# A change to a kernel

A Trainium2 kernel in raw Bass. Each change is traced through the code before it is run; then its result is given, and at the end why.

## The inputs

From the reference program:

~~~python
kernel_name = 'mk_gnn_resnorm_d1_gnn_r32_787cc8'
~~~

The reference program's inputs, by name, type and shape:

~~~text
x: float32 [3125, 128]
src: int32 [103125]
dst: int32 [103125]
edge_type_16: int32 [103125]
edge_weight: float32 [103125]
L0_gnn_W_rel: float32 [3, 16, 128, 128]
L0_gnn_b_rel: float32 [3, 128]
L0_gnn_W_loop: float32 [3, 128, 128]
L0_gnn_W_gat: float32 [3, 128, 128]
L0_gnn_attn_l: float32 [3, 4, 32]
L0_gnn_attn_r: float32 [3, 4, 32]
L0_gnn_b_gat: float32 [3, 128]
L0_gnn_W_fuse: float32 [256, 128]
L0_gnn_b_fuse: float32 [128]
L0_gnn_W_gate: float32 [129, 128]
L0_gnn_b_gate: float32 [128]
~~~

## The kernel

This version passes the check below. Parts that the changes do not touch are left out, as marked.

~~~python
import itertools
from contextlib import ExitStack
import concourse.bass as bass
from concourse import mybir
ALU = mybir.AluOpType
ACT = mybir.ActivationFunctionType
AX = mybir.AxisListType
F32 = mybir.dt.float32
BF16 = mybir.dt.bfloat16
I32 = mybir.dt.int32
U32 = mybir.dt.uint32
P = 128
PAIR = 16
# ... lines 14 to 19 stand in the diff
EPS = 1e-5
def gnn_kernel(nc, x, src, dst, etype, eweight, W_rel, b_rel, W_loop, W_gat, attn_l, attn_r, b_gat,
               W_fuse, b_fuse, W_gate, b_gate, out):
    N, D = x.shape
    E = src.shape[0]
    L, R = W_rel.shape[0], W_rel.shape[1]
    H, DH = attn_l.shape[1], attn_l.shape[2]
    assert D == P and H * DH == D
    T = -(-N // P)
    NP_ = T * P
    EP = 125
    EC = E // EP
    assert EP * EC == E
    ROW = 2 * D + H
    NULL = NP_ * R
# ... lines 35 to 41 stand in the diff
    ZW = D + H + H + D
    HB = 25
    assert EC % (3 * HB) == 0 and T % 2 == 1
    RC = R // 4
    assert RC * D == 512
    LO = 64
    HI = NP_ // LO
    CLS = P
# ... lines 50 to 55 stand in the diff
    assert ROUNDS % 2 == 1 and T % 2 == 1 and T > ROUNDS + 10
    assert HI == 2 * T and T <= HB
    with ExitStack() as ctx:
        def sb(name, shape, dt=F32):
            return ctx.enter_context(nc.sbuf_tensor(name, shape, dt))
        def ps(name, shape):
            return ctx.enter_context(nc.psum_tensor(name, shape, F32))
        def sem(name):
            return ctx.enter_context(nc.semaphore(name))
# ... lines 65 to 75 stand in the diff
        lower = sb("lower", [P, P])
        lo_to_node = [[sb(f"lo_to_node{c}{o}", [P, P]) for o in range(2)] for c in range(2)]
# ... lines 78 to 87 stand in the diff
        attn_tmp = sb("attn_tmp", [P, D])
        wfuse = sb("wfuse", [P, 2, D])
        wgate = sb("wgate", [P, D])
        brel = sb("brel", [P, L])
# ... lines 92 to 99 left out
        meta = sb("meta", [P, T + 1, META])
        hT = [sb(f"hT{i}", [P, P]) for i in range(2)]
        rows = [sb(f"rows{i}", [P, R, ROW]) for i in range(2)]
        degree = sb("degree", [P, T])
        before = sb("before", [P, T])
# ... lines 105 to 121 left out
        tile_slots_f = sb("tile_slots_f", [T, 1])
        tile_slots = sb("tile_slots", [1, T], I32)
        FLAT = 17 * ROW
        late = sb("late", [P, 2 * FLAT])
# ... lines 126 to 139 left out
                 for j in range(3)]
        oh_cls = scratch[:, 0:CLS * T // 2].bitcast(BF16).rearrange("p (v t) -> p v t", t=T)
# ... lines 142 to 149 stand in the diff
        sort_key = sb("sort_key", [EP, 1], U32)
        sort_val = sb("sort_val", [EP, 1], I32)
# ... lines 152 to 163 left out
        slots = {b: home.rearrange("p (k f) -> p k f", f=ROW) for b, home in homes.items()}
# ... lines 165 to 167 left out
        def weighted(b, lo, hi):
            return slots[b][:, lo:hi, D:ROW].rearrange("p k (h e) -> p k h e", e=EX)
        def logits_of(b, lo, hi):
            return slots[b][:, lo:hi, D + DH:ROW:EX]
        stage_head = sb("stage_head", [P, PAIR], U32)
# ... lines 173 to 178 stand in the diff
        blk_start_u = sb("blk_start_u", [P, 1], U32)
        blk_f = sb("blk_f", [P, 2, ELL])
        er_cur = sb("er_cur", [P, 1, H])
        raw = sb("raw", [P, 17, H])
        leaky = sb("leaky", [P, 17, H])
# ... lines 184 to 193 left out
        hgT = sb("hgT", [P, P])
# ... lines 195 to 201 stand in the diff
        nv = sb("newton", [P, 2])
        nv_i = sb("newton_i", [P, 1], I32)
# ... lines 204 to 206 left out
        ps_cnt = ps("ps_cnt", [P, 512])
# ... lines 208 to 233 left out
        s_saved = [sem(f"rows{i}_saved") for i in range(2)]
# ... lines 235 to 264 left out
        s_slots_f = sem("slots_by_tile_ready")
        s_slots_ps = sem("slots_by_tile_in_one_row")
        s_slots = sem("tile_slots_ready")
        s_ell = [sem(f"ell_of_tiles_{t0}_to_{t1 - 1}_gathered") for t0, t1 in ELL_CHUNKS]
        s_ell_ok = sem("ell_ready")
        s_stored = sem("rows_stored")
# ... lines 271 to 280 left out
        s_head = sem("first_pair_staged")
        s_mid = sem("middle_staged")
        s_tail = sem("tail_staged")
        s_staged = sem("hub_indices_staged")
        s_blk = sem("block_step")
        s_landed = {b: sem(f"slots_{b}_landed") for b in ("H", "M1", "T", "M2")}
# ... lines 287 to 289 left out
        s_raw = sem("raw_logits_ready")
        s_leaky = sem("leaky_ready")
# ... lines 292 to 308 left out
        s_norm = sem("norm_step")
# ... lines 310 to 315 stand in the diff
            return ap.rearrange("p (f o) -> p f o", o=1).to_broadcast([ap.shape[0], ap.shape[1], n])
        def counter(eng, name, value):
            reg = eng.alloc_register(name)
            eng.reg_mov(reg, value)
            return reg
        def load_slots(eng, t):
            n = eng.value_load(tile_slots[0:1, bass.ds(t, 1)], min_val=PAIR, max_val=E)
            pairs = eng.alloc_register(f"pairs_{nc.next_id()}")
            in_first = eng.alloc_register(f"in_first_{nc.next_id()}")
# ... lines 325 to 331 left out
        def hub_blocks(eng, pairs):
# ... lines 333 to 336 left out
            eng.reg_sub(blocks, pairs, 1)
            eng.reg_alu(blocks, blocks, (BLOCK // PAIR).bit_length() - 1, ALU.logical_shift_right)
            def groups_of_block():
                eng.reg_alu(now, left, BLOCK // PAIR, ALU.min)
# ... lines 341 to 346 stand in the diff
            sp.dma_start(dst_i[:], dst.rearrange("(p c) -> p c", p=EP)).then_inc(s_dload, 16)
            for l in range(L):
                sp.dma_start(wz[:, l, 0:D + H].rearrange("p (h e) -> p h e", e=EX)[:, :, 0:DH],
                             W_gat[l].rearrange("d (h c) -> d h c", h=H)).then_inc(s_wload, 16)
            sp.dma_start(wz[:, :, D + 2 * H:ZW], W_loop.rearrange("l d o -> d l o")).then_inc(s_wload, 16)
# ... lines 352 to 362 left out
            sp.dma_start(src_i[:], src.rearrange("(p c) -> p c", p=EP)).then_inc(s_eload, 16)
            sp.dma_start(typ_i[:], etype.rearrange("(p c) -> p c", p=EP)).then_inc(s_eload, 16)
            sp.dma_start(dst_next[0:EP - 1, :], dst[1:1 + (EP - 1) * EC].rearrange("(p c) -> p c", p=EP - 1)
                         ).then_inc(s_eload, 16)
            sp.dma_start(dst_next[EP - 1:EP, 0:EC - 1],
                         dst[(EP - 1) * EC + 1:E].rearrange("(p c) -> p c", p=1)).then_inc(s_eload, 16)
            sp.dma_start(dst_next[EP - 1:EP, EC - 1:EC],
                         dst[E - 1:E].rearrange("(p c) -> p c", p=1)).then_inc(s_eload, 16)
            sp.dma_start(ew[:], eweight.rearrange("(p c) -> p c", p=EP)).then_inc(s_ewload, 16)
            load_x(ROUNDS, T - 1, s_xload[1])
            sp.wait_ge(s_const, 2)
            sp.dma_start(meta_nat[0:N - (T - 1) * P, T - 1, M_X:M_ELL], x[(T - 1) * P:N, :]).then_inc(s_xload[2], 16)
            n_rows = counter(sp, "sp_rows", 2)
            def save_rows(t, k):
                to = table[0][bass.ds(t * (P * R), P * R), :].rearrange("(p r) f -> p (r f)", r=R)
                sp.wait_ge(s_rows, n_rows)
                sp.reg_add(n_rows, n_rows, 1)
                sp.dma_start(to, rows[k][:].rearrange("p r f -> p (r f)")).then_inc(s_saved[k], 16)
            with sp.Fori(0, T // 2) as i:
                save_rows(2 * i, 0)
                save_rows(2 * i + 1, 1)
            save_rows(T - 1, 0)
# ... lines 385 to 390 stand in the diff
            g.memset(meta_nat[:, T - 1, :], 0.0).then_inc(s_const, 1)
            g.memset(ones[:], 1.0).then_inc(s_const, 1)
            pool.wait_ge(s_const, 2)
            g.affine_select(out=ident[:], in_=ones[:], pattern=[[-1, P]], compare_op=ALU.is_equal, fill=0.0,
                            base=0, channel_multiplier=1).then_inc(s_const, 1)
            g.affine_select(out=upper[:], in_=ones[:], pattern=[[1, P]], compare_op=ALU.is_gt, fill=0.0,
                            base=0, channel_multiplier=-1).then_inc(s_const, 1)
            g.affine_select(out=lower[:], in_=ones[:], pattern=[[-1, P]], compare_op=ALU.is_gt, fill=0.0,
                            base=0, channel_multiplier=1).then_inc(s_const, 1)
            for c in range(2):
                for o in range(2):
                    g.affine_select(out=lo_to_node[c][o][:], in_=ones[:], pattern=[[-2, P]], compare_op=ALU.is_equal,
# ... lines 403 to 409 stand in the diff
            g.memset(null_row[:], 0.0).then_inc(s_const, 1)
            pool.wait_ge(s_const, CONSTS - 3)
            g.memset(null_row[:, D + DH:ROW:EX], NEG).then_inc(s_const, 1)
            g.iota(meta_nat[:, :, M_ID], [[P, T]], base=0, channel_multiplier=1,
                   allow_small_or_imprecise_dtypes=True).then_inc(s_const, 1)
            g.memset(meta_nat[:, 0:T - 1, 3], 0.0).then_inc(s_const, 1)
# ... lines 416 to 422 stand in the diff
                           ).then_inc(s_edge_saved, 16)
            pool.dma_start(wfuse[:], W_fuse.rearrange("(k d) o -> d k o", k=2)).then_inc(s_bload, 16)
            pool.dma_start(wgate[:], W_gate[0:D, :]).then_inc(s_bload, 16)
            for l in range(L):
# ... lines 427 to 438 left out
            with pool.If(bad > 0):
# ... lines 440 to 445 left out
                pool.dma_start(edge_rows_raw[:].rearrange("(p c) o -> p (c o)", p=EP),
                               edge_rows[0:E, :].rearrange("(p c) o -> p (c o)", p=EP)).then_inc(s_copy, 16)
# ... lines 448 to 450 left out
                with pool.Fori(0, EC) as c:
                    at = c * EP
                    pool.dma_start(sort_key[:], edge_cells[bass.ds(at, EP), :].bitcast(U32)).then_inc(s_sort_ld, 16)
                    pool.dma_start(sort_val[:], edge_rows_raw[bass.ds(at, EP), :]).then_inc(s_sort_ld, 16)
                    pool.dma_start(sort_keys[:], edge_cells[bass.ds(at, EP), :].bitcast(U32).rearrange("c o -> o c")
                                   .to_broadcast([EP, EP])).then_inc(s_sort_ld, 16)
# ... lines 457 to 509 left out
            at = counter(pool, "pool_at", 0)
# ... lines 511 to 531 left out
            def hub_indices(stage, K):
                pool.reg_add(at_now, at, 0)
                here = pool.snap(at_now, min_val=0, max_val=ELL - K)
                g.tensor_copy(stage.bitcast(I32), ell_hub[:, bass.ds(here, K)]).then_inc(s_staged, 1)
# ... lines 536 to 538 left out
            def next_block(t, first):
                def done():
                    pool.wait_ge(s_blk, n_blk)
                    pool.reg_add(n_blk, n_blk, 1)
                with pool.If(first):
                    g.tensor_copy(blk_start[:], meta[:, bass.ds(t, 1), M_START]).then_inc(s_blk, 1)
                    done()
                    g.tensor_copy(blk_left[:], meta[:, bass.ds(t, 1), M_CNT]).then_inc(s_blk, 1)
                    done()
                g.tensor_scalar(blk_start[:], blk_start[:], float(BLOCK), float(E), ALU.add, ALU.min
                                ).then_inc(s_blk, 1)
                done()
                g.tensor_scalar(blk_left[:], blk_left[:], -float(BLOCK), None, ALU.add).then_inc(s_blk, 1)
                done()
                g.tensor_copy(blk_start_u[:], blk_start[:]).then_inc(s_blk, 1)
                done()
                pool.indirect_dma_start(
                    out=ell_hub[:], out_offset=None, in_=edge_rows[:],
                    in_offset=bass.IndirectOffsetOnAxis(ap=blk_start_u[:], axis=0)).then_inc(s_blk_ld, 16)
                pool.wait_ge(s_blk_ld, 16)
                pool.wait_ge(s_acc, n_group)
                pool.wait_ge(s_stored, n_stored_pool)
                with pool.If(first):
                    pool.inc_swdge_sem([s_landed["M2"], s_blk_ld], [16 * PAIR, 16], mode="sub")
# ... lines 563 to 569 stand in the diff
                g.tensor_tensor(blk_f[:, 0], blk_f[:, 0], blk_f[:, 1], ALU.mult).then_inc(s_blk, 1)
                done()
                g.tensor_scalar(ell_hub[:], blk_f[:, 0], float(NULL), None, ALU.add).then_inc(s_blk, 1)
                done()
            def store_tile(l, nth=None):
# ... lines 575 to 582 left out
                pool.indirect_dma_start(
                    out=table[(l + 1) % 2][0:NP_ * R, :].rearrange("(n r) f -> n (r f)", r=R),
                    out_offset=bass.IndirectOffsetOnAxis(ap=stage_id[:], axis=0),
                    in_=rows[0][:].rearrange("p r f -> p (r f)"), in_offset=None).then_inc(s_stored, 16)
                pool.reg_add(n_stored_pool, n_stored_pool, 16)
            def store_result(t):
                pool.wait_ge(s_yo, t + 1)
                pool.indirect_dma_start(
                    out=out, out_offset=bass.IndirectOffsetOnAxis(ap=id_u[:, t:t + 1], axis=0),
                    in_=yo[:, t, :], in_offset=None, bounds_check=N - 1, oob_is_err=False).then_inc(s_out, 16)
            def tile(l, t):
                n, pairs, in_first = load_slots(pool, t)
                pool.wait_ge(s_head, n_tile)
                free("H")
                gather(l, "H", stage_head)
                if l < L - 1:
                    with pool.If(t > 1):
                        store_tile(l)
                with pool.If(in_first > 1):
                    pool.wait_ge(s_mid, n_tile)
                    free("M1")
                    gather(l, "M1", stage_mid[:, 0:PAIR])
                    with pool.If(in_first > 2):
                        free("M2")
                        gather(l, "M2", stage_mid[:, PAIR:2 * PAIR])
                        with pool.If(in_first > 3):
                            free("M1")
                            gather(l, "M1", stage_mid[:, 2 * PAIR:3 * PAIR])
                pool.wait_ge(s_tail, n_tile)
                pool.reg_add(n_tile, n_tile, 1)
                with pool.If(pairs > BLOCK // PAIR):
                    blocks, groups_of_block = hub_blocks(pool, pairs)
                    with pool.Fori(0, blocks) as b:
                        next_block(t, b < 1)
                        pool.reg_mov(at, 0)
                        with pool.Fori(0, groups_of_block()):
                            free("M2")
                            hub_indices(stage_hub[:], PAIR)
                            gather(l, "M2", stage_hub)
                    hub_indices(stage_tail[:], PAIR - 1)
                with pool.If(bits(pool, n, PAIR - 1) > 0):
                    free("T")
                    gather_tail(l, n, PAIR // 2)
# ... lines 626 to 640 left out
        def _(act):
# ... lines 642 to 676 left out
            for t in range(T):
# ... lines 678 to 680 left out
                s.activation(meta[:, t, M_ER:META], ps_er[t % 2], ACT.Copy).then_inc(s_er, 1)
            n_g = counter(act, "act_group", 1)
            n_e = counter(act, "act_epi", 1)
            def group():
                act.wait_ge(s_logit, n_g)
                s.activation(wgt[:, :, :, 0], logit[:], ACT.Exp).then_inc(s_wgt, 1)
                act.reg_add(n_g, n_g, 1)
# ... lines 688 to 703 left out
            def next_rows(l, t):
                if l < L - 1:
                    act.wait_ge(s_stored, n_stored)
# ... lines 707 to 711 left out
                    s.activation(meta[:, bass.ds(t, 1), M_ER:META],
                                 ps_z[:, D + H:ZW].rearrange("p (o f) -> p o f", o=1), ACT.Copy).then_inc(s_rows, 1)
# ... lines 714 to 720 stand in the diff
                groups = act.snap(n_groups, min_val=1, max_val=E // PAIR + 1)
                group()
                if not first:
# ... lines 724 to 736 stand in the diff
                        group()
                if first:
                    act.wait_ge(s_merge_logit, l + 1)
                    s.activation(wgt[:, 0:2, :, 0], logit[:, 0:2], ACT.Exp).then_inc(s_merge_wgt, 1)
            act.wait_ge(s_bload, 16 * (5 + 3 * L))
            act.wait_ge(s_slots, 1)
# ... lines 743 to 754 stand in the diff
                next_rows(l, T - 1)
        @block.tensor
        def _(pe):
# ... lines 758 to 763 left out
            def transpose_x(t, k):
                if t in X_PIECES[1:]:
                    pe.wait_ge(s_xload[X_PIECES.index(t) - 1], 16)
                pe.transpose(mix[k], meta_nat[:, t, M_X:M_ELL], ident[:]).then_inc(s_xT_ps, 1)
# ... lines 768 to 786 left out
            for j in range(3):
                pe.sem_inc(s_oh_used[j], 1)
# ... lines 789 to 837 left out
            pe.matmul(ps_cnt[:, 128:128 + T], ones[:], before[:], start=False, stop=True).then_inc(s_start_ps, 1)
# ... lines 839 to 847 left out
            for c in range(-(-T // 4)):
                tiles = range(4 * c, min(4 * c + 4, T))
                place = (ps_place, ps_cnt)[c % 2][:, 0:len(tiles) * CLS].rearrange("p (t v) -> p t v", v=CLS)
# ... lines 851 to 862 left out
            pe.transpose(ps_cnt[0:T, 0:P], most[:], ident[:]).then_inc(s_most_ps, 1)
            next_tile()
            pe.wait_ge(s_slots_f, 1)
            pe.transpose(ps_cnt[0:1, 128:128 + T], tile_slots_f[:], ident[0:T, 0:T]).then_inc(s_slots_ps, 1)
            for t in range(next(tile), T):
                natural_tile(t, t % 2, next_x=t < T - 1)
            def transpose_ranked(t, k):
                pe.transpose(mix[k], meta[:, t, M_X:M_ELL], ident[:]).then_inc(s_xT_ps, 1)
            pe.wait_ge(s_meta_first, 16)
# ... lines 872 to 877 stand in the diff
                pe.reg_add(n_hT[k], n_hT[k], 1)
# ... lines 879 to 884 left out
            pe.wait_ge(s_bload, 16 * (5 + 3 * L))
            pe.wait_ge(s_slots, 1)
            n_e = counter(pe, "pe_epi", 1)
            n_e0 = counter(pe, "pe_epi0", 1)
            def transpose_sums(l):
                pe.wait_ge(s_h2, n_h)
                pe.transpose(mix[0], hr[:], ident[:])
                pe.transpose(mix[1], hg[:].rearrange("p h c -> p (h c)"), ident[:]).then_inc(s_T_ps, 1)
# ... lines 893 to 920 left out
            def tile(l):
                transpose_sums(l)
                pe.reg_add(n_h, n_h, 1)
                fuse(l)
                gate(l)
                next_table(l)
# ... lines 927 to 930 left out
        def _(dve):
            v = nc.vector
            done = 0
            def step(ins):
                nonlocal done
                done += 1
                ins.then_inc(s_v, 1)
                dve.wait_ge(s_v, done)
# ... lines 939 to 950 left out
            def onehots(batch, j):
                dve.wait_ge(s_oh_used[j], n)
                at = batch * HB
# ... lines 954 to 990 left out
            v.scalar_tensor_tensor(src_i[:], src_i[:], float(R), typ_i[:], ALU.mult, ALU.add).then_inc(s_edge_rows, 1)
            step(v.tensor_tensor(dst_next[:], dst_i[:], dst_next[:], ALU.is_gt))
            v.tensor_reduce(unsorted_f[0:EP, :], dst_next[:], AX.X, ALU.add).then_inc(s_uns_in, 1)
            dve.wait_ge(s_ewload, 16)
            v.tensor_reduce(wsum[0:EP, 0:1], ew[:], AX.X, ALU.add).then_inc(s_tws, 1)
            count_rounds(ROUNDS // 2, ROUNDS)
            dve.wait_ge(s_hist, 1)
            v.tensor_copy(counts[:].rearrange("p v c -> p (v c)"), ps_cnt[:, 0:2 * HI]).then_inc(s_cnt, 1)
# ... lines 999 to 1008 left out
            v.tensor_scalar(unsorted_i[:], ps_cnt[0:1, 256:257], 1.0, None, ALU.min).then_inc(s_uns, 1)
            step(v.tensor_copy(starts[:], ps_cnt[:, 128:128 + T]))
            v.tensor_copy(start_u[:], starts[:]).then_inc(s_start, 1)
            step(v.tensor_scalar(tw_mean[:], ps_cnt[:, 260:261], 1.0 / E, None, ALU.mult))
            v.tensor_tensor(oh_cls, bc(cls[:], CLS), values[:, :, 0:T], ALU.is_equal).then_inc(s_cls, 1)
            step(v.tensor_scalar(half_i[:], degree[:], 1.0, None, ALU.add))
            step(v.tensor_scalar(half_i[:], half_i[:], 1, None, ALU.logical_shift_right))
# ... lines 1016 to 1022 stand in the diff
                                 ).then_inc(s_cls_cum, 1)
            dve.wait_ge(s_above_ps, 1)
            step(v.tensor_copy(cls_above[:], ps_place[:, 128:129]))
# ... lines 1026 to 1028 left out
            def diagonals(c):
                tiles = chunks[c]
                v.tensor_tensor(diag[c % 2][:, 0:len(tiles)], bc(ident[:], len(tiles)),
                                bc_last(cls_base[:, tiles[0]:tiles[-1] + 1], CLS), ALU.mult).then_inc(s_diag, 1)
            diagonals(0)
            diagonals(1)
            for c, tiles in enumerate(chunks):
                dve.wait_ge(s_place_ps, c + 1)
                place = (ps_place, ps_cnt)[c % 2][:, 0:len(tiles) * CLS].rearrange("p (t v) -> p t v", v=CLS)
# ... lines 1038 to 1051 left out
            dve.wait_ge(s_bload, 16 * (5 + 3 * L))
            step(v.tensor_scalar(gate_bias[:], bgate[:, 1:2], tw_mean[:], bgate[:, 0:1], ALU.mult, ALU.add))
            v.tensor_scalar(gate_bias[:], gate_bias[:], 0.5, None, ALU.mult).then_inc(s_gbias, 1)
# ... lines 1055 to 1093 left out
            step(v.tensor_copy(rank_tile[:], in_tile_u[:]))
            step(v.tensor_tensor(in_tile, bc(rank_tile[:], T), bc_last(iota_slot[:, 0:T], T), ALU.is_equal))
# ... lines 1096 to 1103 stand in the diff
            dve.wait_ge(s_slots_ps, 1)
# ... lines 1105 to 1111 stand in the diff
            v.tensor_tensor(blk_start_u[SPLIT:P, :], first[:, M_START:M_START + 1], first[:, M_HALF:M_HALF + 1], ALU.add
                            ).then_inc(s_half_start, 1)
            v.tensor_tensor(second[:, M_START:M_START + 1], first[:, M_START:M_START + 1],
                            first[:, M_HALF:M_HALF + 1], ALU.add)
# ... lines 1116 to 1136 stand in the diff
            n_lowered = counter(dve, "v_lowered", 1)
            n_norm = counter(dve, "v_norm", 1)
# ... lines 1139 to 1141 left out
            tail_lands = counter(dve, "v_tail_lands", 0)
            meta_flat = meta[:].rearrange("p t f -> p (t f)")
# ... lines 1144 to 1153 stand in the diff
                v.memset(logits_of("T", 1, slots_of_tail + 1), LEAST)
            def stage_this_tail(t, in_tail, in_first):
                with dve.If(in_tail > HALF):
# ... lines 1157 to 1176 stand in the diff
                dve.wait_ge(s_peak, n_g)
                v.tensor_tensor(logit[:, lo:K + 1], leaky[:, lo:K + 1], peak[:].to_broadcast([P, K + 1 - lo, H]),
# ... lines 1179 to 1185 stand in the diff
                v.tensor_reduce(acc[:, 0:D], messages(b, lo, K + 1).rearrange("p k d -> p d k"), AX.X, ALU.add
                                ).then_inc(s_part, 1)
                if meanwhile:
                    meanwhile()
                dve.wait_ge(s_keep, n_g)
                dve.wait_ge(s_wgt, n_g)
                v.tensor_tensor(weighted(b, lo, K + 1), weighted(b, lo, K + 1),
                                wgt[:, lo:K + 1].to_broadcast([P, K + 1 - lo, H, EX]), ALU.mult).then_inc(s_product, 1)
                dve.wait_ge(s_part, n_g)
                dve.wait_ge(s_product, n_g)
                v.tensor_reduce(acc[:, D:ROW], slots[b][:, lo:K + 1, D:ROW].rearrange("p k f -> p f k"), AX.X, ALU.add
                                ).then_inc(s_acc, 1)
                dve.reg_add(n_g, n_g, 1)
            n_c = counter(dve, "v_carried", 1)
            def start_tile(l, t):
                if l == 0:
                    dve.wait_ge(s_er, n_t)
                v.tensor_copy(er_cur[:], meta[:, bass.ds(t, 1), M_ER:M_LOOP]).then_inc(s_tile, 1)
# ... lines 1204 to 1237 left out
            def epilogue(l, t):
# ... lines 1239 to 1244 left out
                elif l == L - 1:
# ... lines 1246 to 1250 left out
                    v.tensor_scalar(yo[:, bass.ds(t, 1)].rearrange("p o f -> p (o f)"), y[:], mv[:, 0:1], nv[:, 0:1],
                                    ALU.subtract, ALU.mult).then_inc(s_yo, 1)
                else:
                    dve.wait_ge(s_T, n_T)
                if l < L - 1:
                    dve.reg_add(n_T, n_T, 1)
                    dve.wait_ge(s_stored, n_stored)
                    dve.reg_add(n_stored, n_stored, 16)
                    v.tensor_copy(stage_id[:].bitcast(I32), id_u[:, bass.ds(t, 1)].bitcast(I32)).then_inc(s_id, 1)
# ... lines 1260 to 1274 left out
            def tile(l, t, first=False):
                n, pairs, in_first = load_slots(dve, t)
# ... lines 1277 to 1283 stand in the diff
                with dve.If(in_first > 1):
                    group("M1")
                    with dve.If(in_first > 2):
                        group("M2")
                        with dve.If(in_first > 3):
                            group("M1")
                            with dve.If(pairs > BLOCK // PAIR):
                                blocks, groups_of_block = hub_blocks(dve, pairs)
                                dve.reg_mov(lower_by, 16 * PAIR)
                                with dve.Fori(0, blocks):
                                    dve.wait_ge(s_lowered, n_lowered)
                                    dve.reg_add(n_lowered, n_lowered, 1)
                                    dve.reg_sub(low, n_land["M2"], lower_by)
                                    dve.reg_alu(n_land["M2"], low, 16 * PAIR, ALU.max)
                                    dve.reg_mov(lower_by, 16 * BLOCK)
                                    with dve.Fori(0, groups_of_block()):
                                        group("M2")
                stage_next_mid(t)
                with dve.If(in_tail > 0):
                    dve.wait_ge(s_tail, n_t)
                    dve.reg_alu(tail_lands, n, PAIR - 1, ALU.bitwise_and)
                    dve.reg_alu(tail_lands, tail_lands, 16, ALU.mult)
                    dve.reg_add(n_land["T"], n_land["T"], tail_lands)
                    with dve.If(in_tail > HALF):
                        group("T", K=PAIR - 1)
                    with dve.Else():
                        group("T", K=HALF)
                if first:
                    merge_halves(l)
                end_tile(t)
# ... lines 1314 to 1341 left out
~~~

## The check

Each version is built for the chip and then run in the instruction-level simulator with its race detector on. The run must end, and the outputs must be finite and agree with the reference within bounds. A version can fail by a data race, a semaphore race, a deadlock, NaN or inf, wrong values, a read of memory that it has not written, or a refusal by the build. The simulator fills memory that was never written with NaN and refuses most reads of bytes that still belong to an earlier tile.

## Change 1, to the kernel above

~~~diff
--- before.py
+++ after.py
@@ -14,6 +14,7 @@
 HALF = 8
 BLOCK = 64
 ELL = BLOCK + PAIR
+LIST = ELL + 2
 NEG = -1.0e30
 LEAST = -1.0e37
 SLOPE = 0.2
@@ -35,7 +36,8 @@
     EX = DH + 1
     M_START, M_CNT, M_ID, M_HALF, M_X = 0, 1, 2, 3, 4
     M_ELL = M_X + D
-    SCATTERED = M_ELL + ELL
+    M_LIST = M_ELL + 1
+    SCATTERED = M_ELL + LIST
     M_ER = SCATTERED
     M_LOOP = M_ER + H
     META = M_LOOP + D
@@ -50,6 +52,10 @@
     SPLIT = P // 2
     assert N + SPLIT <= NP_
     CONSTS = 17
+    BY_SP = 80
+    BY_ACT = P - BY_SP
+    LOADED = 16
+    assert BY_SP % LOADED == 0 and BY_ACT % LOADED == 0
     ROUNDS = EC // (3 * HB)
     HISTORY = 5
     X_PIECES = (0, 2, ROUNDS, T - 1)
@@ -65,11 +71,12 @@
         def dram(name, shape, dt=F32):
             return nc.dram_tensor(name, shape, dt).ap()
         table = [dram(f"table{i}", [NP_ * R + 1, ROW]) for i in range(2)]
-        edge_rows = dram("edge_rows", [E + ELL, 1], I32)
+        edge_rows = dram("edge_rows", [E + LIST, 1], I32)
         edge_rows_raw = dram("edge_rows_raw", [E, 1], I32)
         edge_cells = dram("edge_cells", [E, 1], I32)
         cursors = dram("cursors", [NP_, 1])
         meta_ranked = dram("meta_ranked", [NP_, SCATTERED])
+        lone_rows = dram("lone_rows", [T, P], I32)
         ident = sb("ident", [P, P])
         ones = sb("ones", [P, P])
         upper = sb("upper", [P, P])
@@ -78,10 +85,10 @@
         upper_bf = sb("upper_bf", [P, P], BF16)
         lo_pairs = sb("lo_pairs", [P, LO, 2], BF16)
         iota_row = sb("iota_row", [P, P], BF16)
-        iota_slot = sb("iota_slot", [P, ELL])
+        iota_slot = sb("iota_slot", [P, LIST])
         null_row = sb("null_row", [P, ROW])
         zeros_bf = sb("zeros_bf", [P, P], BF16)
-        tail_idx = sb("tail_idx", [P, ELL], I32)
+        tail_idx = sb("tail_idx", [P, LIST], I32)
         wrel = sb("wrel", [P, L, R * D])
         wz = sb("wz", [P, L, ZW])
         attn = sb("attn", [P, 2, L, D])
@@ -142,8 +149,8 @@
         diag, picked = ([scratch[:, CLS * T // 2 + (2 * i + j) * 512:][:, 0:512].rearrange("p (t v) -> p t v", t=4)
                          for j in range(2)] for i in range(2))
         assert CLS * T // 2 + 4 * 512 <= 3 * W
-        ell_valid = late[:, 6 * EC:6 * EC + T * ELL // 2].bitcast(BF16).rearrange("p (t j) -> p t j", t=T)
-        assert T * ELL // 2 <= 2 * EC
+        ell_valid = late[:, 6 * EC:6 * EC + T * LIST // 2].bitcast(BF16).rearrange("p (t j) -> p t j", t=T)
+        assert T * LIST % 2 == 0 and T * LIST // 2 <= 2 * EC
         in_tile = scratch[:, 0:T * T].rearrange("p (v t) -> p v t", t=T)
         ELL_CHUNKS = ((0, 9), (9, 17), (17, T))
         ell_int = meta_nat[:, :, M_ELL:SCATTERED].bitcast(I32)
@@ -173,6 +180,11 @@
         stage_mid = sb("stage_mid", [P, BLOCK - PAIR], U32)
         stage_tail = sb("stage_tail", [P, PAIR - 1], U32)
         stage_hub = sb("stage_hub", [P, PAIR], U32)
+        lone = sb("lone", [P, T])
+        lone_at = sb("lone_at", [T, P], I32)
+        lone_sp = sb("lone_sp", [1, 2 * BY_SP], I32)
+        lone_act = sb("lone_act", [1, 2 * BY_ACT], I32)
+        lone_row = sb("lone_row", [P, 2 * ROW])
         stage_id = sb("stage_id", [P, 1], U32)
         blk_start = sb("blk_start", [P, 1])
         blk_left = sb("blk_left", [P, 1])
@@ -195,7 +207,8 @@
         hc = sb("hc", [P, P])
         th = sb("th", [P, P])
         y = sb("y", [P, D])
-        yo = sb("yo", [P, T, D])
+        yo = wrel[:].rearrange("p l f -> p (l f)")[:, 0:T * D].rearrange("p (t d) -> p t d", d=D)
+        assert T * D <= (L - 1) * R * D
         stats = sb("stats", [P, 6])
         mv = sb("mv", [P, 2])
         ve = sb("ve", [P, 1])
@@ -310,6 +323,15 @@
         s_gated = sem("gating_step")
         s_yo = sem("normed_ready")
         s_out = sem("output_saved")
+        s_lone = sem("lone_edges_picked")
+        s_lone_ps = sem("lone_edges_transposed")
+        s_lone_at = sem("places_of_lone_rows_ready")
+        s_lone_saved = sem("places_of_lone_rows_saved")
+        s_at_sp = sem("places_loaded_for_sync")
+        s_at_act = sem("places_loaded_for_scalar")
+        s_lone_sp = sem("lone_rows_fetched_by_sync")
+        s_lone_act = sem("lone_rows_fetched_by_scalar")
+        s_taken = sem("lone_rows_taken")
         def bc(ap, n):
             return ap.rearrange("p (o f) -> p o f", o=1).to_broadcast([ap.shape[0], n, ap.shape[1]])
         def bc_last(ap, n):
@@ -341,6 +363,13 @@
                 eng.reg_sub(left, left, now)
                 return eng.snap(now, min_val=1, max_val=BLOCK // PAIR)
             return eng.snap(blocks, min_val=1, max_val=E // BLOCK), groups_of_block
+        table_flat = [table[i].rearrange("(o n) f -> o (n f)", o=1) for i in range(2)]
+        def fetch_lone(eng, l, parity, places, at, lanes, landed, regs):
+            eng.reg_load(regs, places[0:1, at:at + len(regs)])
+            for reg, p in zip(regs, lanes):
+                place = eng.snap(reg, min_val=0, max_val=NULL * ROW)
+                eng.dma_start(lone_row[p:p + 1, bass.ds(parity, ROW)], table_flat[l % 2][:, bass.ds(place, ROW)]
+                              ).then_inc(landed, 16)
         block = ctx.enter_context(nc.Block())
         @block.sync
         def _(sp):
@@ -385,6 +414,32 @@
             by_rank = meta_ranked[:].rearrange("(t p) f -> p t f", p=P)
             sp.wait_ge(s_scatter, 16 * T)
             sp.dma_start(meta[:, 2:T, 0:SCATTERED], by_rank[:, 2:T, :]).then_inc(s_meta, 16)
+            sp.wait_ge(s_lone_at, 1)
+            sp.dma_start(lone_rows, lone_at[:]).then_inc(s_lone_saved, 16)
+            sp.wait_ge(s_lone_saved, 16)
+            regs = [sp.alloc_register(f"sp_place{i}") for i in range(LOADED)]
+            n_at = counter(sp, "sp_at", 16)
+            n_taken = counter(sp, "sp_taken", 1)
+            lone_all = lone_rows.rearrange("(o t) p -> o (t p)", o=1)
+            def lone_tile(l, t, k):
+                sp.dma_start(lone_sp[:, k * BY_SP:(k + 1) * BY_SP], lone_all[:, bass.ds(t * P, BY_SP)]
+                             ).then_inc(s_at_sp, 16)
+                sp.wait_ge(s_taken, n_taken)
+                sp.wait_ge(s_at_sp, n_at)
+                sp.reg_add(n_at, n_at, 16)
+                sp.reg_add(n_taken, n_taken, 1)
+                for c in range(0, BY_SP, LOADED):
+                    fetch_lone(sp, l, k * ROW, lone_sp, k * BY_SP + c, range(c, c + LOADED), s_lone_sp, regs)
+            for k in range(2):
+                sp.wait_ge(s_saved[k], 16 * (T // 2 + 2 - k))
+            sp.wait_ge(s_stored, 16)
+            sp.wait_ge(s_out, 16)
+            for l in range(L):
+                if l:
+                    sp.wait_ge(s_stored, 16 * (1 + l * T))
+                with sp.Fori(0, T // 2) as i:
+                    lone_tile(l, 2 * i + 1, 1)
+                    lone_tile(l, 2 * i + 2, 0)
         @block.gpsimd
         def _(pool):
             g = nc.gpsimd
@@ -403,7 +458,7 @@
                                     fill=0.0, base=2 * LO * o - c, channel_multiplier=1).then_inc(s_const, 1)
             g.iota(iota_row[:], [[1, P]], base=0, channel_multiplier=0,
                    allow_small_or_imprecise_dtypes=True).then_inc(s_const, 1)
-            g.iota(iota_slot[:], [[1, ELL]], base=0, channel_multiplier=0,
+            g.iota(iota_slot[:], [[1, LIST]], base=0, channel_multiplier=0,
                    allow_small_or_imprecise_dtypes=True).then_inc(s_const, 1)
             g.memset(zeros_bf[:], 0.0).then_inc(s_const, 1)
             g.memset(tail_idx[:], 0).then_inc(s_const, 1)
@@ -416,7 +471,7 @@
             pool.wait_ge(s_const, CONSTS)
             pool.dma_start(table[0][NULL:NULL + 1, :], null_row[0:1, :]).then_inc(s_stored, 16)
             pool.dma_start(table[1][NULL:NULL + 1, :], null_row[0:1, :]).then_inc(s_out, 16)
-            pool.dma_start(edge_rows[E:E + ELL, :].rearrange("(o c) k -> o (c k)", o=1), tail_idx[0:1, :]
+            pool.dma_start(edge_rows[E:E + LIST, :].rearrange("(o c) k -> o (c k)", o=1), tail_idx[0:1, :]
                            ).then_inc(s_edge_saved, 16)
             pool.wait_ge(s_edge_rows, 1)
             pool.dma_start(edge_rows[0:E, :].rearrange("(p c) o -> p (c o)", p=EP), src_i[:]
@@ -563,7 +618,7 @@
                 with pool.Else():
                     pool.inc_swdge_sem([s_landed["M2"], s_blk_ld], [16 * BLOCK, 16], mode="sub")
                 pool.sem_inc(s_lowered, 1)
-                g.tensor_scalar(blk_f[:, 0], iota_slot[:], blk_left[:], None, ALU.is_lt).then_inc(s_blk, 1)
+                g.tensor_scalar(blk_f[:, 0], iota_slot[:, 0:ELL], blk_left[:], None, ALU.is_lt).then_inc(s_blk, 1)
                 done()
                 g.tensor_scalar(blk_f[:, 1], ell_hub[:], -float(NULL), None, ALU.add).then_inc(s_blk, 1)
                 done()
@@ -714,7 +769,27 @@
                     act.reg_add(n_tab, n_tab, 1)
             n_stored = counter(act, "act_stored", 16)
             n_groups = counter(act, "act_groups", 0)
-            def tile(l, t, first=False):
+            places = [act.alloc_register(f"act_place{i}") for i in range(LOADED)]
+            n_at = counter(act, "act_at", 16)
+            n_taken = counter(act, "act_taken", 1)
+            n_parity = counter(act, "act_parity", 0)
+            lone_all = lone_rows.rearrange("(o t) p -> o (t p)", o=1)
+            def lone_places(t):
+                act.dma_start(lone_act[:, 0:BY_ACT], lone_all[:, bass.ds((t + 1) * P + BY_SP, BY_ACT)]
+                              ).then_inc(s_at_act, 16)
+            def lone_chunk(l, c):
+                if c == 0:
+                    act.wait_ge(s_at_act, n_at)
+                    act.reg_add(n_at, n_at, 16)
+                    act.wait_ge(s_taken, n_taken)
+                    act.reg_add(n_taken, n_taken, 1)
+                    act.reg_sub(n_parity, ROW, n_parity)
+                here = act.snap(n_parity, min_val=0, max_val=ROW)
+                fetch_lone(act, l, here, lone_act, c * LOADED,
+                           range(BY_SP + c * LOADED, BY_SP + (c + 1) * LOADED), s_lone_act, places)
+            def tile(l, t, first=False, lone=True):
+                if lone:
+                    lone_places(t)
                 n = act.value_load(tile_slots[0:1, bass.ds(t, 1)], min_val=PAIR, max_val=E)
                 act.reg_add(n_groups, n, PAIR - 1)
                 act.reg_alu(n_groups, n_groups, PAIR.bit_length() - 1, ALU.logical_shift_right)
@@ -724,13 +799,24 @@
                     transposed(l)
                     fused(l)
                     gate(l)
+                if lone:
+                    if first and l:
+                        act.wait_ge(s_stored, 16 * (1 + l * T))
+                    lone_chunk(l, 0)
                 with act.If(groups > 1):
                     group()
+                    if lone:
+                        lone_chunk(l, 1)
                     with act.If(groups > 2):
                         group()
+                with act.Else():
+                    if lone:
+                        lone_chunk(l, 1)
                 if not first:
                     next_rows(l, act.snap(n_last, min_val=0, max_val=T - 1))
                     act.reg_add(n_last, n_last, 1)
+                if lone:
+                    lone_chunk(l, 2)
                 with act.If(groups > 3):
                     act.reg_sub(n_groups, n_groups, 3)
                     with act.Fori(0, act.snap(n_groups, min_val=1, max_val=E // PAIR)):
@@ -743,12 +829,17 @@
             act.wait_ge(s_gbias, 1)
             for k in range(2):
                 act.wait_ge(s_saved[k], 16 * (T // 2 + 2 - k))
+            act.wait_ge(s_lone_saved, 16)
+            act.wait_ge(s_stored, 16)
+            act.wait_ge(s_out, 16)
             n_last = counter(act, "act_last_tile", 0)
             for l in range(L):
                 act.reg_mov(n_last, 0)
+                act.reg_mov(n_parity, 0)
                 tile(l, 0, first=True)
-                with act.Fori(1, T) as t:
+                with act.Fori(1, T - 1) as t:
                     tile(l, t)
+                tile(l, T - 1, lone=False)
                 transposed(l)
                 fused(l)
                 gate(l)
@@ -872,6 +963,8 @@
             pe.wait_ge(s_rows, T + 1)
             transpose_ranked(0, 1)
             pe.wait_ge(s_meta, 16)
+            pe.wait_ge(s_lone, 1)
+            pe.transpose(ps_cnt[0:T, 256:256 + P], lone[:], ident[:]).then_inc(s_lone_ps, 1)
             for t in range(T):
                 k = (t + 1) % 2
                 pe.wait_ge(s_hT[k], n_hT[k])
@@ -1016,7 +1109,7 @@
             v.tensor_copy(meta_nat[:, :, M_HALF], half_i[:])
             v.tensor_copy(meta_nat[:, :, M_CNT], degree[:])
             v.tensor_copy(meta_nat[:, :, M_START], starts[:])
-            step(v.tensor_tensor(ell_valid, bc(iota_slot[:], T), bc_last(degree[:], ELL), ALU.is_lt))
+            step(v.tensor_tensor(ell_valid, bc(iota_slot[:], T), bc_last(degree[:], LIST), ALU.is_lt))
             dve.wait_ge(s_cls_ps, 1)
             step(v.tensor_copy(cls_count[:], ps_place[:, 64:64 + T]))
             v.tensor_tensor_scan(cls_cum[:], ones[:, 0:T], cls_count[:], 0.0, ALU.mult, ALU.add
@@ -1096,8 +1189,7 @@
             step(v.tensor_tensor(in_tile, in_tile, bc(degree[:], T), ALU.mult))
             v.tensor_reduce(most[:], in_tile, AX.X, ALU.max).then_inc(s_most, 1)
             dve.wait_ge(s_most_ps, 1)
-            step(v.tensor_reduce(tile_slots_f[:], ps_cnt[0:T, 0:P], AX.X, ALU.max))
-            v.tensor_scalar(tile_slots_f[:], tile_slots_f[:], float(PAIR), None, ALU.max).then_inc(s_slots_f, 1)
+            v.tensor_reduce(tile_slots_f[:], ps_cnt[0:T, 0:P], AX.X, ALU.max).then_inc(s_slots_f, 1)
             v.memset(acc[:], 0.0).then_inc(s_acc, 1)
             v.memset(logit[:], 0.0)
             v.memset(slots["T"], 0.0).then_inc(s_fill, 1)
@@ -1105,7 +1197,9 @@
             step(v.tensor_copy(tile_slots[:], ps_cnt[0:1, 128:128 + T]))
             step(v.tensor_scalar(tile_slots[:, 0:1], tile_slots[:, 0:1], 1.0, None, ALU.add))
             step(v.tensor_scalar(tile_slots[:, 0:1], tile_slots[:, 0:1], 1, None, ALU.logical_shift_right))
-            v.tensor_scalar(tile_slots[:, 0:1], tile_slots[:, 0:1], float(PAIR), None, ALU.max).then_inc(s_slots, 1)
+            step(v.tensor_scalar(tile_slots[:, 0:1], tile_slots[:, 0:1], float(PAIR), None, ALU.max))
+            v.tensor_scalar(tile_slots[:, 1:T], tile_slots[:, 1:T], -1.0, float(PAIR), ALU.add, ALU.max
+                            ).then_inc(s_slots, 1)
             dve.wait_ge(s_meta_first, 16)
             first, second = meta[0:SPLIT, 0], meta[SPLIT:P, 0]
             v.tensor_copy(blk_start_u[0:SPLIT, :], first[:, M_START:M_START + 1])
@@ -1116,21 +1210,31 @@
             step(v.tensor_tensor(second[:, M_CNT:M_CNT + 1], first[:, M_CNT:M_CNT + 1], first[:, M_HALF:M_HALF + 1],
                                  ALU.subtract))
             step(v.tensor_copy(first[:, M_CNT:M_CNT + 1], first[:, M_HALF:M_HALF + 1]))
-            step(v.tensor_scalar(blk_f[:, 0], iota_slot[:], meta[:, 0, M_CNT:M_CNT + 1], None, ALU.is_lt))
+            step(v.tensor_scalar(blk_f[:, 0], iota_slot[:, 0:ELL], meta[:, 0, M_CNT:M_CNT + 1], None, ALU.is_lt))
             dve.wait_ge(s_half_lists, 16)
             step(v.scalar_tensor_tensor(blk_f[:, 1], ell_hub[:], -float(NULL), blk_f[:, 0], ALU.add, ALU.mult))
-            step(v.tensor_scalar(meta[:, 0, M_ELL:M_ELL + ELL], blk_f[:, 1], float(NULL), None, ALU.add))
-            v.tensor_copy(stage_head[:], meta[:, 0, M_ELL:M_ELL + PAIR]).then_inc(s_head, 1)
-            v.tensor_copy(stage_mid[:], meta[:, 0, M_ELL + PAIR:M_ELL + BLOCK]).then_inc(s_mid, 1)
+            step(v.tensor_scalar(meta[:, 0, M_LIST:M_LIST + ELL], blk_f[:, 1], float(NULL), None, ALU.add))
+            v.tensor_copy(stage_head[:], meta[:, 0, M_LIST:M_LIST + PAIR]).then_inc(s_head, 1)
+            v.tensor_copy(stage_mid[:], meta[:, 0, M_LIST + PAIR:M_LIST + BLOCK]).then_inc(s_mid, 1)
             v.tensor_copy(meta[:, T, M_ELL:SCATTERED], meta[:, 0, M_ELL:SCATTERED]).then_inc(s_wrap, 1)
             dve.wait_ge(s_wrap, 1)
             dve.wait_ge(s_meta, 16)
+            v.tensor_copy(lone[:], meta[:, 0:T, M_ELL]).then_inc(s_lone, 1)
+            v.tensor_scalar(meta[:, 1:T, M_START], meta[:, 1:T, M_START], 1.0, None, ALU.add)
+            step(v.tensor_scalar(meta[:, 1:T, M_CNT], meta[:, 1:T, M_CNT], -1.0, None, ALU.add))
             v.tensor_copy(id_u[:], meta[:, 0:T, M_ID]).then_inc(s_ids, 1)
+            dve.wait_ge(s_lone_ps, 1)
+            v.tensor_scalar(lone_at[:], ps_cnt[0:T, 256:256 + P], float(ROW), None, ALU.mult).then_inc(s_lone_at, 1)
             dve.wait_ge(s_ids, 1)
             dve.wait_ge(s_fill, 1)
             dve.wait_ge(s_acc, 1)
             dve.wait_ge(s_slots, 1)
             dve.sem_inc(s_h2, 1)
+            dve.sem_inc(s_taken, 2)
+            n_lone = counter(dve, "v_lone", 0)
+            n_lone_sp = counter(dve, "v_lone_sp", 16 * BY_SP)
+            n_lone_act = counter(dve, "v_lone_act", 16 * BY_ACT)
+            n_took = counter(dve, "v_took", 3)
             n_land = {b: counter(dve, f"v_land_{b}", 16 * K if b != "T" else 0) for b, K in GROUPS.items()}
             n_g = counter(dve, "v_group", 1)
             n_t = counter(dve, "v_tile", 1)
@@ -1144,10 +1248,10 @@
             n_stored = counter(dve, "v_stored", 16)
             def stage_next_head(t):
                 dve.wait_ge(s_head, n_t)
-                v.tensor_copy(stage_head[:], meta_flat[:, bass.ds((t + 1) * META + M_ELL, PAIR)]).then_inc(s_head, 1)
+                v.tensor_copy(stage_head[:], meta_flat[:, bass.ds((t + 1) * META + M_LIST, PAIR)]).then_inc(s_head, 1)
             def stage_next_mid(t):
                 dve.wait_ge(s_mid, n_t)
-                v.tensor_copy(stage_mid[:], meta_flat[:, bass.ds((t + 1) * META + M_ELL + PAIR, BLOCK - PAIR)]
+                v.tensor_copy(stage_mid[:], meta_flat[:, bass.ds((t + 1) * META + M_LIST + PAIR, BLOCK - PAIR)]
                               ).then_inc(s_mid, 1)
             def clear_tail(slots_of_tail):
                 v.memset(messages("T", 1, slots_of_tail + 1), 0.0)
@@ -1157,20 +1261,32 @@
                     clear_tail(PAIR - 1)
                 with dve.Else():
                     clear_tail(HALF)
-                at = dve.snap(in_first * PAIR + (t * META + M_ELL), min_val=0, max_val=(T + 1) * META - PAIR)
+                at = dve.snap(in_first * PAIR + (t * META + M_LIST), min_val=0, max_val=(T + 1) * META - PAIR)
                 v.tensor_copy(stage_tail[:], meta_flat[:, bass.ds(at, PAIR - 1)]).then_inc(s_tail, 1)
-            def group(b, first=False, meanwhile=None, K=PAIR):
+            def take_lone(t):
+                dve.wait_ge(s_lone_sp, n_lone_sp)
+                dve.wait_ge(s_lone_act, n_lone_act)
+                dve.reg_add(n_lone_sp, n_lone_sp, 16 * BY_SP)
+                dve.reg_add(n_lone_act, n_lone_act, 16 * BY_ACT)
+                dve.reg_alu(n_lone, t, 1, ALU.bitwise_and)
+                dve.reg_mul(n_lone, n_lone, ROW)
+                here = dve.snap(n_lone, min_val=0, max_val=ROW)
+                v.tensor_copy(slots["H"][:, 0], lone_row[:, bass.ds(here, ROW)]).then_inc(s_taken, 1)
+                dve.wait_ge(s_taken, n_took)
+                dve.reg_add(n_took, n_took, 1)
+            def group(b, first=False, lone=False, meanwhile=None, K=PAIR):
                 lo = 1 if first else 0
+                new = 0 if lone else 1
                 dve.wait_ge(s_landed[b], n_land[b])
                 if b != "T":
                     dve.reg_add(n_land[b], n_land[b], 16 * K)
                 dve.wait_ge(s_acc, n_g)
-                v.tensor_tensor(raw[:, 1:K + 1], logits_of(b, 1, K + 1), er_cur[:].to_broadcast([P, K, H]), ALU.add
-                                ).then_inc(s_raw, 1)
+                v.tensor_tensor(raw[:, new:K + 1], logits_of(b, new, K + 1),
+                                er_cur[:].to_broadcast([P, K + 1 - new, H]), ALU.add).then_inc(s_raw, 1)
                 dve.wait_ge(s_raw, n_g)
-                v.scalar_tensor_tensor(leaky[:, 1:K + 1], raw[:, 1:K + 1], SLOPE, raw[:, 1:K + 1], ALU.mult, ALU.max
-                                       ).then_inc(s_leaky, 1)
-                v.memset(logits_of(b, 1, K + 1), 1.0)
+                v.scalar_tensor_tensor(leaky[:, new:K + 1], raw[:, new:K + 1], SLOPE, raw[:, new:K + 1],
+                                       ALU.mult, ALU.max).then_inc(s_leaky, 1)
+                v.memset(logits_of(b, new, K + 1), 1.0)
                 dve.wait_ge(s_leaky, n_g)
                 v.tensor_reduce(peak[:, 0], leaky[:, lo:K + 1].rearrange("p k h -> p h k"), AX.X, ALU.max
                                 ).then_inc(s_peak, 1)
@@ -1179,7 +1295,7 @@
                                 ALU.subtract).then_inc(s_logit, 1)
                 dve.wait_ge(s_logit, n_g)
                 v.tensor_copy(leaky[:, 0:1], peak[:]).then_inc(s_keep, 1)
-                if not first:
+                if not (first or lone):
                     v.tensor_copy(slots[b][:, 0], acc[:]).then_inc(s_carried, 1)
                     dve.wait_ge(s_carried, n_c)
                     dve.reg_add(n_c, n_c, 1)
@@ -1277,7 +1393,9 @@
                 in_tail = bits(dve, n, PAIR - 1)
                 stage_this_tail(t, in_tail, in_first)
                 start_tile(l, t)
-                group("H", first=True, meanwhile=lambda: stage_next_head(t))
+                if not first:
+                    take_lone(t)
+                group("H", first=first, lone=not first, meanwhile=lambda: stage_next_head(t))
                 if not first:
                     epilogue(l, dve.snap(n_last, min_val=0, max_val=T - 1))
                     dve.reg_add(n_last, n_last, 1)
~~~

### Trace

1. Hunks in order.
- Constants: `LIST = ELL + 2` and `M_LIST = M_ELL + 1`. Metadata rows grow to `M_ELL + LIST`.
- Split: `BY_SP = 80`, `BY_ACT = 48`, `LOADED = 16`.
- DRAM: `edge_rows` gets `LIST` padding rows, and `lone_rows` [T, P] is new.
- `iota_slot`, `tail_idx` and `ell_valid` widen.
- New SBUF: `lone`, `lone_at`, `lone_sp`, `lone_act`, `lone_row` [P, 2*ROW].
- `yo` becomes a view of `wrel`.
- Nine semaphores and the `fetch_lone` helper are added.
- Sync: `lone_tile` loops. Pool: wider iota and padding, and `[:, 0:ELL]` in the hub code.
- Scalar: `lone_places`, three `lone_chunk` calls per tile, and the last tile peeled off.
- Tensor: one transpose into `ps_cnt[0:T, 256:384]`.
- Vector: tile counts lowered by one, start and count shifted by one, `lone_at`, `take_lone`, and `group(lone=...)` covering slot 0.

2. Sizes first. `RC * D == 512` with D = 128 gives RC = 4 and R = 16. `ELL_CHUNKS` needs T above 17, and T is odd and at most 25. BLOCK = 64 and PAIR = 16 give ELL = 80 and LIST = 82. T*82 is even. `yo` needs T*128 <= (L-1)*16*128, so L is at least 3 for T above 16. SBUF growth is small: `lone_row` adds 2*ROW floats, while the T*D floats of the old `yo` are returned.

3. Does `yo` overwrite live weights? It is written only at `l == L - 1` and stays within the first L-1 layer blocks of `wrel`. The table for the last layer is produced during layer L-2. Its stores feed `s_stored`, and Sync waits for `16 * (1 + l * T)` before the last layer's lone fetches. Vector's tile 1, which precedes the first epilogue of that layer, waits for those fetches. The old weights are therefore finished with. Closed.

4. Are list positions consistent? `M_ELL` holds the first edge. The list from `M_LIST` has 81 places: 80 for `ELL` plus one. Tiles 1 to T-1 get `M_START` + 1 and `M_CNT` - 1, and `tile_slots[:, 1:T]` gets -1 followed by a max with 16. Tile 0 writes its split list at `M_LIST:M_LIST + ELL` and does not use a lone edge. The hub code compares `iota_slot[:, 0:ELL]` with `blk_left` and writes the result to the [P, ELL] `blk_f[:, 0]`. The offset agrees everywhere it is printed.

5. Are the lone places well formed? Vector copies `meta[:, 0:T, M_ELL]` to `lone` and increments `s_lone`. Tensor waits for it, transposes to PSUM columns 256:384 and increments `s_lone_ps`. Vector waits for that, then multiplies by ROW into int32 `lone_at`. NULL is at most 3200*16 = 51200. With D = 128 and H a few heads, the product for ROW near 260 is about 13.3 million, below 2^24. Vector reading PSUM and writing SBUF is legal. Sync waits for `s_lone_at`, stores, and waits for `s_lone_saved` 16, and Scalar waits for the same semaphore before its first load.

6. Which table bytes do layer-0 fetches need? Both issuers wait on `s_saved[k]`, on `s_stored` 16 and on `s_out` 16, which cover table rows and null rows. For l > 0, Sync waits for `16 * (1 + l * T)`, as does Scalar at `if first and l`. The read side is ordered.

7. Is `lone_sp` overwritten while in use? Half k is reloaded two tiles later. Sync's `reg_load` of the older half comes earlier in its own stream, and each load is preceded by a wait on `s_at_sp` with n_at = 16, 32, ... Only one places DMA is outstanding on that semaphore at a time, because the next is issued after the wait. Sound.

8. Is `lone_row` overwritten before it is read? Vector starts with `dve.sem_inc(s_taken, 2)`. Sync's tile 1 waits for 1, tile 2 for 2, tile 3 for 3. The third increment comes from the copy in `take_lone(1)`. Tile 3 uses the half of tile 1, so the write follows the read. The two halves alternate properly, including across layers: tile T-1 has parity 0 and the next layer's tile 1 has parity 1.

9. What does `s_lone_sp` count? `fetch_lone` issues one DMA per partition, each `.then_inc(landed, 16)`, so there are 80 per tile, 1280 in total. Both halves, `k * ROW` with k = 1 and k = 0, use this single semaphore. Vector waits for `n_lone_sp` = 1280 at tile 1, 2560 at tile 2, and so on.

10. First trips on Sync. Tile 1: places load, `s_taken >= 1` holds, 80 fetches are issued. Tile 2: places load, `s_at_sp >= 32`, and `s_taken >= 2` holds already from the initial 2. Another 80 fetches are then issued. Between the batches there is no wait on `s_lone_sp`, and `s_at_sp` counts only the places DMAs. Up to 160 fetches may be issued before Vector's wait for 1280 has passed, carrying 2560 in increments.

11. Can Vector's wait for 1280 be met wrongly? Suppose 79 fetches of tile 1 and one of tile 2 are counted: 79*16 + 16 = 1280. `take_lone(1)` then proceeds without the count showing every partition of half 1 written. Does the common Sync queue forbid this? The Trainium skill, in its DMA page, says completion is not FIFO per issuing engine, that two in-flight DMAs sharing one semaphore can satisfy the earlier threshold, and asks for one semaphore per in-flight slot. The wait can be met by different increments.

12. A middle trip. After `take_lone(1)`, `s_taken` is 3, and Sync may issue tile 3 before Vector has passed its wait for tile 2. Vector's wait for 2560 can be filled by increments of tile 3. Last trip of a layer: tile T-1 may overlap tile T-2 in the same way. The overlap is the steady state of the two-deep buffer.

13. Does Scalar have the same fault? Tile 0 fetches for tile 1, tile 1 for tile 2. Before its `lone_chunk(l, 0)`, Scalar's tile 1 runs `group()`, which waits for `s_logit`. Vector produces that logit after `take_lone(1)` has waited for 16*48 = 768. So the older 48 fetches are proven landed before the newer are issued. Only Sync lacks such a link through Vector: its gate there is `s_taken`, primed with 2.

14. Large values: `s_lone_sp` ends at 1280*(T-1)*L, at least 69120 with T = 19 and L = 3. The Trainium skill does not give a semaphore's upper value. This is a secondary doubt, and it would be met late.

15. Vector's slot 0: `take_lone` writes `slots["H"][:, 0]`, then waits on `s_taken` with `n_took` = 3, 4, ..., so its copy has completed before the logits are read. `raw` and `leaky` have 17 slots, enough for K + 1 - 0.

16. Weighing. The layout, the table reads and the buffer reuse hold up. The earliest fault is on Sync at tiles 1 and 2 of layer 0: one semaphore for both halves, with an intermediate threshold. The unordered read of `lone_row` is its consequence, so a data race report is the second possibility; the semaphore itself is the root. The forecast is a semaphore race.

Verdict before the run: it fails with a semaphore race (chance of passing: 14 in 100).

### Result

The version failed with a semaphore race.

~~~text
SemaphoreRace: DVE (I-12065) waits for semaphore $223 lone_rows_fetched_by_sync >= 1280, which can be met by SP (I-138) (incremented it to 16), SP (I-143) (incremented it to 32), SP (I-148) (incremented it to 48), SP (I-153) (incremented it to 64), SP (I-158) (incremented it to 80), SP (I-163) (incremented it to 96), SP (I-168) (incremented it to 112), SP (I-173) (incremented it to 128), SP (I-178) (incremented it to 144), SP (I-183) (incremented it to 160), SP (I-188) (incremented it to 176), SP (I-193) (incremented it to 192), SP (I-198) (incremented it to 208), SP (I-203) (incremented it to 224), SP (I-208) (incremented it to 240), SP (I-213) (incremented it to 256), SP (I-219) (incremented it to 272), SP (I-224) (incremented it to 288), SP (I-229) (incremented it to 304), SP (I-234) (incremented it to 320), SP (I-239) (incremented it to 336), SP (I-244) (incremented it to 352), SP (I
~~~

## Trying a fix

Steps 10 and 11 found this: the cut message's `>= 1280` is `take_lone` on `$223`. Sync must see each batch land before issuing another. Waiting there avoids choosing semaphores by parity on Vector. Separate counts per layer also answer step 14's doubt.

~~~diff
--- before.py
+++ after.py
@@ -330,5 +330,5 @@
         s_at_sp = sem("places_loaded_for_sync")
         s_at_act = sem("places_loaded_for_scalar")
-        s_lone_sp = sem("lone_rows_fetched_by_sync")
+        s_lone_sp = [sem(f"lone_rows_of_layer_{l}_fetched_by_sync") for l in range(L)]
         s_lone_act = sem("lone_rows_fetched_by_scalar")
         s_taken = sem("lone_rows_taken")
@@ -421,4 +421,5 @@
             n_at = counter(sp, "sp_at", 16)
             n_taken = counter(sp, "sp_taken", 1)
+            n_fetched = counter(sp, "sp_fetched", 16 * BY_SP)
             lone_all = lone_rows.rearrange("(o t) p -> o (t p)", o=1)
             def lone_tile(l, t, k):
@@ -430,5 +431,7 @@
                 sp.reg_add(n_taken, n_taken, 1)
                 for c in range(0, BY_SP, LOADED):
-                    fetch_lone(sp, l, k * ROW, lone_sp, k * BY_SP + c, range(c, c + LOADED), s_lone_sp, regs)
+                    fetch_lone(sp, l, k * ROW, lone_sp, k * BY_SP + c, range(c, c + LOADED), s_lone_sp[l], regs)
+                sp.wait_ge(s_lone_sp[l], n_fetched)
+                sp.reg_add(n_fetched, n_fetched, 16 * BY_SP)
             for k in range(2):
                 sp.wait_ge(s_saved[k], 16 * (T // 2 + 2 - k))
@@ -436,4 +439,5 @@
             sp.wait_ge(s_out, 16)
             for l in range(L):
+                sp.reg_mov(n_fetched, 16 * BY_SP)
                 if l:
                     sp.wait_ge(s_stored, 16 * (1 + l * T))
@@ -1264,6 +1268,6 @@
                 at = dve.snap(in_first * PAIR + (t * META + M_LIST), min_val=0, max_val=(T + 1) * META - PAIR)
                 v.tensor_copy(stage_tail[:], meta_flat[:, bass.ds(at, PAIR - 1)]).then_inc(s_tail, 1)
-            def take_lone(t):
-                dve.wait_ge(s_lone_sp, n_lone_sp)
+            def take_lone(l, t):
+                dve.wait_ge(s_lone_sp[l], n_lone_sp)
                 dve.wait_ge(s_lone_act, n_lone_act)
                 dve.reg_add(n_lone_sp, n_lone_sp, 16 * BY_SP)
@@ -1394,6 +1398,8 @@
                 stage_this_tail(t, in_tail, in_first)
                 start_tile(l, t)
-                if not first:
-                    take_lone(t)
+                if first:
+                    dve.reg_mov(n_lone_sp, 16 * BY_SP)
+                else:
+                    take_lone(l, t)
                 group("H", first=first, lone=not first, meanwhile=lambda: stage_next_head(t))
                 if not first:
~~~

Every fetch of a later batch now follows Sync's wait for the full count of the batch before, so no later increment can stand in for a missing one, and tile t + 1 is still fetched while Vector works on tile t. A layer's count stays at or below 1280 * 24 = 30720. The new risks are L - 1 extra semaphores and the register restart at tile 0. A fault that the race hid, perhaps in the left-out lines, weighs more. Chance of passing: 72 in 100.

The patched version passed the check.

The run confirms the added wait and the per-layer counts together; neither was tested alone, and the patched version was not run on a chip. The patch cures the fault and keeps both halves of `lone_row`, but the next places load also waits. The message did not call for the per-layer counts; `s_lone_act` stays cumulative over all layers.

## Why change 1 failed

The rule is in the Trainium skill's DMA page: DMAs need not complete in issue order on an issuing engine, and two in flight on one semaphore can satisfy the earlier threshold. Before the change neither `s_lone_sp` nor a second half existed.

The trace in hindsight. The forecast was right, with the right cause. Step 11 decided it, and steps 9 and 10 supply the 80 fetches and the wait primed with 2. Step 13 holds: Scalar's `group()` comes before the next `lone_chunk(l, 0)`.

Step 2 is false in "gives RC = 4 and R = 16": `RC = R // 4` allows R from 16 to 19. With R = 19 and T = 19, L = 2 would meet the assert, so step 2's "L is at least 3" and step 14's "at least 69120" rest on R = 16, which the printed input shapes give, with L = 3, and the assert does not. Step 5's bound of 51200 for NULL rests on the same R; with R = 19 it is 3200 × 19 = 60800, and the product with a ROW of 260 is about 15.8 million, still below 2^24.

The patched version splits the count by layer, so its run does not settle step 14's doubt about one running total. Steps 3 and 13 partly rest on left-out lines.

To carry over. When two batches of DMAs increment one semaphore, as in a prefetch made two deep by a primed credit, check whether batch n+1 can be issued both before the consumer has passed its wait for batch n and before batch n is known to have landed; if it can, the intermediate threshold does not prove that batch n has landed.
